# A change to a kernel

A Trainium2 kernel in Tile. Each change is traced through the code before it is run; then its result is given, and at the end why.

## The kernel

This version passes the check below. Parts that the changes do not touch are left out, as marked.

~~~python
from contextlib import ExitStack
import math
import concourse.bass as bass
import concourse.tile as tile
from concourse import mybir
from concourse.masks import make_identity
from concourse._compat import with_exitstack
F32 = mybir.dt.float32
F32R = mybir.dt.float32r
I32 = mybir.dt.int32
BF16 = mybir.dt.bfloat16
AF = mybir.ActivationFunctionType
ALU = mybir.AluOpType
P = 128
EG = 7
SLOTS = 64
class EdgePlan:
    def __init__(self, n_nodes, n_tiles, n_free, nb):
# ... lines 19 to 23 left out
        for j in range(n_tiles):
            lo = max((n for n in range(n_nodes) if edge_of(n, 1) <= j * P), default=0)
            hi = min((n for n in range(n_nodes) if edge_of(n, -1) > j * P + P - 1), default=n_nodes)
            window.append((lo, hi))
# ... lines 28 to 41 left out
        for k in range(self.groups):
# ... lines 43 to 51 left out
            self.of_sum.setdefault(bs, []).append(unit)
    def row(self, node):
        return node // self.each * P + node % self.each
class Plan:
# ... lines 56 to 59 left out
    def op(self, engine, us, fn, after=(), take=(), give=(), lag=0.08, rank=None, order=False, level=None, at=0.0):
        o = Plan.Op()
        o.engine, o.us, o.fn, o.take, o.give, o.lag, o.rank, o.level = engine, us, fn, list(take), list(give), lag, rank, level
        o.least = at
        if engine == "PE":
            o.lag = max(lag, self.behind)
        o.after = [(a, a.us if order and a.engine == engine else a.us + (0.0 if a.engine == engine == "PE" else a.lag))
                   for a in after if a is not None]
        o.n, o.at, o.nexts = len(self.ops), None, []
        for a, _ in o.after:
            a.nexts.append(o)
        self.ops.append(o)
        return o
    def emit(self):
        for o in reversed(self.ops):
            o.tail = o.us + o.lag + max((b.tail for b in o.nexts), default=0.0)
# ... lines 76 to 80 left out
    def times(self):
# ... lines 82 to 85 left out
        while left:
# ... lines 87 to 90 left out
            for o in left:
                if o.least > t + 1e-6 or free.get(o.engine, 0.0) > t + 1e-6 or any(buffers[k] < o.take.count(k) for k in o.take):
                    continue
                if any(a.at is None or a.at + d > t + 1e-6 for a, d in o.after):
# ... lines 95 to 97 left out
            for o in can.values():
                if any(buffers[k] < o.take.count(k) for k in o.take):
                    continue
                o.at = t
                for k in o.take:
                    buffers[k] -= 1
                back += [(t + o.us + o.lag, k) for k in o.give]
                free[o.engine] = t + o.us
                left.remove(o)
                order.append(o)
            if not can:
                times = [e[0] for e in back] + list(free.values()) + [o.least for o in left]
                times += [max(a.at + d for a, d in o.after) for o in left
                          if o.after and all(a.at is not None for a, _ in o.after)]
                t = min(x for x in times if x > t + 1e-6)
        return order
@with_exitstack
def gnn_layer(ctx, tc, x, edges, edge_groups, firsts, fourths, windows, w_self, w_rel, w_ffn1, w_ffn2, brel_in, rows_in, cols_in, out, n_edges):
    nc = tc.nc
    N, D = out.shape
    R = w_rel.shape[0]
    F = w_ffn1.shape[1]
    NT = edges.shape[2]
    NB = -(-N // P)
    NP = NB * P
# ... lines 123 to 128 stand in the diff
    OUTER = ep.dense
    inner = ep.inner
    B0 = inner[0]
    ND = len(OUTER)
    INNER = len(inner)
    SL = windows.shape[1] // 4
    GROUP0, GROUPS = ep.group0, ep.groups
    assert list(ep.order) == list(range(NB))
    PE, DVE, ACT, POOL, SP = (getattr(mybir.EngineType, n) for n in ("PE", "DVE", "Activation", "Pool", "SP"))
    const = ctx.enter_context(tc.tile_pool(name="const", bufs=1))
    work = ctx.enter_context(tc.tile_pool(name="work", bufs=4))
    dram = ctx.enter_context(tc.tile_pool(name="dram", bufs=1, space=bass.MemoryType.DRAM))
    ps = ctx.enter_context(tc.tile_pool(name="ps", bufs=8, space=bass.MemoryType.PSUM))
    ROWS = 51
    def row(name, dtype=F32, shape=(P, D)):
        return const.tile(list(shape), dtype, tag="row", name=name, bufs=ROWS)
    def bank(name, shape=(P, D), dtype=F32):
        return ps.tile(list(shape), dtype, tag="ps", name=name)
# ... lines 147 to 160 left out
    early, late, hot = Carved("w1", KD * F), Carved("rows", 4 * D), Carved("w2", KF * D)
    xs = const.tile([P, NB, D], F32, tag="xs", name="xs")
    ed = const.tile([P, 4, NT], I32, name="ed")
    brel = const.tile([P, D], F32, name="brel")
    brel_4 = const.tile([P, D], F32R, name="brel_4")
    cols = const.tile([P, KF + 2 * KD], F32, name="cols")
    bf1, g1_T, b1_T = cols[:, :KF], cols[:, KF:KF + KD], cols[:, KF + KD:]
    bself_bc, bf2_bc = row("bself"), row("bf2")
    first_of_tile = early.take(NT, dtype=I32)
    def load_x(to, b0, b1):
        nc.sync.dma_start(to[:, b0:b1, :], bass.AP(tensor=x.tensor, offset=x.offset + b0 * NG * D,
                                                   ap=[[D, P], [NG * D, b1 - b0], [1, D]]))
    def load_rows(to, i0, i1):
        nc.sync.dma_start(to, bass.AP(tensor=rows_in.tensor, offset=rows_in.offset + i0 * D,
                                      ap=[[0, P], [1, (i1 - i0) * D]]))
    raw = {}
    def load_w(r, k):
        raw[r, k] = row(f"w_{r}_{k}")
        w = w_self if r == R else w_rel[r]
        nc.sync.dma_start(raw[r, k], w[k * P:(k + 1) * P, :])
    nc.scalar.dma_start(xs[:, 0, D // 2:], x[:P, D // 2:])
    nc.sync.dma_start(xs[:, 0, :D // 2], x[:P, :D // 2])
    load_w(0, 0)
    load_x(xs, 1, 2)
    nc.sync.dma_start(first_of_tile, firsts)
    for k in range(1, KD):
        load_w(0, k)
    load_x(xs, 2, 3)
    load_x(xs, 3, NB)
    zeros = row("zeros", BF16, (P, 2 * D))[:, :D]
    nc.vector.memset(zeros, 0.0)
    ident = const.tile([P, P], F32, name="ident")
    make_identity(nc, ident)
# ... lines 194 to 217 left out
    grid = const.tile([P, NG, TB], BF16, name="grid")
    keys = const.tile([P, HB, TP], BF16, name="keys")
    lows = [hot.take(UNIT // TB, P, TB, dtype=BF16) for _ in range(2)]
    highs = [hot.take(UNIT // TP, 3 * HB, TP, dtype=BF16) for _ in range(2)]
    eqs = const.tile([P, UNIT // TP, HB, TP], BF16, name="eqs")
    def node_constants():
# ... lines 224 to 227 left out
        for b in range(NB):
            n = ep.size[b]
            nc.vector.tensor_scalar(node_f[:n, b:b + 1], place[:n], float(ep.first[b]), None, op0=ALU.add)
            if b in inner:
                nc.vector.tensor_scalar(xw[:n, 0, b - B0:b - B0 + 1], place[:n], float(b * P), None, op0=ALU.add)
    def hot_constants():
        nc.gpsimd.iota(keys, pattern=[[1, HB], [0, TP]], base=0, channel_multiplier=0,
                       allow_small_or_imprecise_dtypes=True)
        for t in lows:
            nc.gpsimd.memset(t[:, :, NG:NG + 1, :], 1.0)
            nc.gpsimd.memset(t[:, :, NG + 1:, :], 0.0)
        nc.gpsimd.iota(grid, pattern=[[1, NG], [0, TB]], base=0, channel_multiplier=0,
                       allow_small_or_imprecise_dtypes=True)
    def row_constants():
        nc.gpsimd.iota(node_row, pattern=[[1, NP]], base=0, channel_multiplier=0,
                       allow_small_or_imprecise_dtypes=True)
    def aggregate(st, name):
        n = st.shape[0]
        t = work.tile([P, 4], F32, tag="mv", name=f"mv_{name}", bufs=6)
        nc.vector.bn_aggr(t[:n, 0:2], st)
        nc.vector.tensor_scalar(t[:n, 2:3], t[:n, 1:2], EPS, None, op0=ALU.add)
        return t[:n]
    def root(t):
        n = t.shape[0]
        nc.gpsimd.tensor_tensor(t[:, 3:4], t[:, 2:3], half[:n], op=ALU.pow)
    def turn(in_, name, k0=0, k1=KD):
        p = bank(f"tp_{name}", (P, KD, P))
        for k in range(k0, k1):
# ... lines 256 to 262 stand in the diff
        return const.tile([P, KD, P], dtype, tag="T1", name=f"{name}_{b}")
    def by_block(tiles):
        return [tiles[b // 2][:, :, b % 2 * P:(b % 2 + 1) * P] for b in range(NB)]
    hT = by_block([turned_tile(b, "hT") for b in range(0, NB, 2)])
    table = dram.tile([R * NP, D], F32, name="table")
    kept = {}
    def bias_rows():
        n = (P - NG) * D
        nc.sync.dma_start(bass.AP(tensor=table.tensor, offset=table.offset + NG * D, ap=[[NP * D, R], [P * D, NB], [1, n]]),
                          bass.AP(tensor=brel_in.tensor, offset=brel_in.offset, ap=[[n, R], [0, NB], [1, n]]))
    def new_rows(c):
        kept[c] = row(f"m_{c}")
        nc.sync.dma_start(kept[c][NG:NG + 1, :], brel_in[c // NB:c // NB + 1, :D])
    def store_rows(c):
        row0, n = c * P, NG // 16 * 16
        nc.sync.dma_start(table[row0:row0 + n, :], kept[c][:n])
        nc.sync.dma_start(table[row0 + n:row0 + NG, :], kept[c][n:NG])
    fl = const.tile([P, 3, NT], F32, name="fl")
    src_f, dst_f, typ_f = fl[:, 0, :], fl[:, 1, :], fl[:, 2, :]
    wgt = ed[:, 3, :].bitcast(F32)
# ... lines 283 to 287 left out
    def set_limits(a):
        j0 = 0
        for j in range(1, NT + 1):
            if j == NT or limits[j][a] != limits[j0][a]:
                nc.gpsimd.memset(lim[:, a, j0:j], float(limits[j0][a]))
# ... lines 293 to 295 left out
    def blocks_of(out, of):
        nc.vector.tensor_scalar(out, of, 1.0 / NG, 0.5 / NG - 0.5, op0=ALU.mult, op1=ALU.add)
        nc.vector.tensor_scalar(out, out, NEAR, None, op0=ALU.add)
        nc.vector.tensor_scalar(out, out, -NEAR, None, op0=ALU.add)
    def edge_columns():
        nc.vector.tensor_copy(fl, ed[:, 0:3, :])
        blocks_of(shift, fl[:, 0:2, :])
        nc.vector.scalar_tensor_tensor(dst_mod, shift[:, 1, :], -float(NG), dst_f, op0=ALU.mult, op1=ALU.add)
        nc.vector.scalar_tensor_tensor(fl[:, 0:2, :], shift, float(P - NG), fl[:, 0:2, :], op0=ALU.mult, op1=ALU.add)
        nc.vector.scalar_tensor_tensor(row_i, typ_f, float(NP), src_f, op0=ALU.mult, op1=ALU.add)
    cnt = const.tile([P, 1], F32, name="cnt")
    def count_outside():
# ... lines 308 to 310 left out
        nc.vector.scalar_tensor_tensor(cnt, x_valid, -4.0, cnt, op0=ALU.mult, op1=ALU.add)
    def total_outside():
        pcnt = bank("pcnt")
        nc.tensor.matmul(pcnt[0:1, 0:1], cnt, ones, start=True, stop=False)
        nc.tensor.matmul(pcnt[0:1, 0:1], x_missing, ones, start=False, stop=True)
        nc.vector.tensor_scalar(n_out, pcnt[0:1, 0:1], 4.0 * n_edges, None, op0=ALU.add)
# ... lines 317 to 319 left out
    before = const.tile([P, 4, NB], F32, name="before")
# ... lines 321 to 329 left out
    def rows_of(table_, at, to, a, e):
        for b in range(a, e):
            nc.gpsimd.indirect_dma_start(out=to(b), out_offset=None, in_=table_[:, :],
                                         in_offset=bass.IndirectOffsetOnAxis(ap=at[:, b:b + 1], axis=0))
    def find_tiles(a, e):
# ... lines 335 to 337 left out
        nc.vector.tensor_scalar(at_f[:, 0, a:e], before[:, 0, a:e], -1.0, 0.0, op0=ALU.add, op1=ALU.max)
# ... lines 339 to 341 left out
    def find_windows(a, e):
        nc.vector.tensor_copy(ends[:, a:e, :N4], dst_4[:, a:e])
        before_node(before[:, 1, :], ends[:, a:e, :N4], N4, a, e)
        nc.vector.scalar_tensor_tensor(before[:, 1, a:e], at_f[:, 0, a:e], float(N4), before[:, 1, a:e],
                                       op0=ALU.mult, op1=ALU.add)
        nc.vector.tensor_scalar(at_f[:, 1, a:e], before[:, 1, a:e], -1.0, 0.0, op0=ALU.add, op1=ALU.max)
# ... lines 348 to 369 left out
    def slot_fields():
# ... lines 371 to 375 left out
        nc.vector.scalar_tensor_tensor(low, block, -float(NG), src_, op0=ALU.mult, op1=ALU.add)
        nc.vector.tensor_copy(fields[:, :, 0], both(low))
        nc.vector.scalar_tensor_tensor(fields[:, :, 1, 0], typ_, float(NB), block, op0=ALU.mult, op1=ALU.add)
# ... lines 379 to 388 left out
    Q = P // 4
    HALF = slice(2 * Q, P)
    def load_brel():
        for q in range(4):
            nc.sync.dma_start(brel[q * Q:q * Q + R], brel_in[:, :D])
    def low_brel():
        nc.vector.tensor_sub(brel_4[HALF], brel[HALF], brel_4[HALF].bitcast(F32))
    deg = const.tile([P, INNER, R], F32, name="deg")
    def relation_degrees():
        typ_ = found[:, :INNER, :SL]
        of = slot_f.rearrange("p q b s -> p (q b s)")[:, :INNER * R * SL].rearrange("p (b r s) -> p b r s", b=INNER, r=R)
        nc.vector.tensor_copy(typ_, win[:, ND:, 2, :])
        for r in range(R):
            nc.vector.scalar_tensor_tensor(of[:, :, r, :], typ_, float(r), slot_w[:, ND:], op0=ALU.is_equal, op1=ALU.mult)
        nc.vector.reduce_sum(deg, of, axis=mybir.AxisListType.X)
        nc.vector.tensor_copy(deg_4[:, :, :, :R], deg.unsqueeze(2).to_broadcast([P, INNER, 4, R]))
    def turn_degrees(box):
        p = box["p"] = bank("deg_t")
        for n in range(INNER):
            nc.tensor.transpose(p[:, n * P:(n + 1) * P], deg_4[:, n].rearrange("p q r -> p (q r)"), ident)
    def high_degrees(box):
        box["p"] = box["p"][:, :INNER * P].rearrange("r (n p) -> r n p", p=P)
        nc.scalar.copy(deg_T, box["p"])
    def low_degrees(box):
        for q in (1, 3):
            at = slice(q * Q, (q + 1) * Q)
            nc.vector.tensor_sub(deg_T[at], box["p"][at], deg_T[at].bitcast(F32))
    def first_edges():
        before_node(before[:, 2, :], ends_w[:, ND:, 0:4], 4, ND, NB)
        nc.vector.scalar_tensor_tensor(before[:, 2, ND:], at_f[:, 1, ND:], 4.0, before[:, 2, ND:], op0=ALU.mult, op1=ALU.add)
        g = xw[:, 1, :]
        nc.vector.tensor_scalar(g, before[:, 2, ND:], -(GROUP0 * P + (EG - 1) / 2), 1.0 / EG, op0=ALU.add, op1=ALU.mult)
        nc.vector.tensor_scalar(g, g, NEAR, None, op0=ALU.add)
        nc.vector.tensor_scalar(g, g, -NEAR, 0.0, op0=ALU.add, op1=ALU.max)
        nc.vector.tensor_scalar(x_group, g, float(GROUPS * P), None, op0=ALU.min)
# ... lines 424 to 428 left out
    def first_columns():
        nc.vector.tensor_copy(x_cols, x_edges[:, :, :, 0:3])
        blocks_of(x_step, x_cols[:, :, :, 0:2])
        nc.vector.scalar_tensor_tensor(x_cols[:, :, :, 0:2], x_step, float(P - NG), x_cols[:, :, :, 0:2], op0=ALU.mult, op1=ALU.add)
        nc.vector.scalar_tensor_tensor(x_row, x_cols[:, :, 1:, 2], float(NP), x_cols[:, :, 1:, 0], op0=ALU.mult, op1=ALU.add)
# ... lines 434 to 444 left out
    def group_columns():
# ... lines 446 to 449 left out
        nc.vector.scalar_tensor_tensor(inside, d, float((inner[-1] + 1) * P), wgt_g, op0=ALU.is_lt, op1=ALU.mult)
        nc.vector.scalar_tensor_tensor(inside, d, float(B0 * P), inside, op0=ALU.is_ge, op1=ALU.mult)
# ... lines 452 to 455 left out
    def turn_fields(d, box):
        p = box["p"] = bank(f"tf_{d}", (P, 5, P), BF16)
        for f in range(5):
            nc.tensor.transpose(p[:, f, :], fields[:, d, f].rearrange("p h s -> p (h s)"), ident_b)
    def copy_fields(d, box):
        t = turned_fields[d] = const.tile([P, 5, SL], BF16, tag="turned", name=f"turned_{d}", bufs=3)
        for h in range(2):
            nc.scalar.copy(t[h * SL:(h + 1) * SL], box["p"][h * SL:(h + 1) * SL, :, h::2])
    def slot_hots(d, u):
# ... lines 465 to 467 left out
        def pairs(f):
            return of[:, f].rearrange("p (a t) -> p a t", t=TP).unsqueeze(2).to_broadcast([P, np_, HB, TP])
        nc.vector.tensor_tensor(low[:, :, :NG, :],
                                of[:, 0].rearrange("p (a t) -> p a t", t=TB).unsqueeze(2).to_broadcast([P, nb_, NG, TB]),
                                grid.unsqueeze(1).to_broadcast([P, nb_, NG, TB]), op=ALU.is_equal)
        nc.vector.tensor_tensor(eqs, pairs(1), keys.unsqueeze(1).to_broadcast([P, np_, HB, TP]), op=ALU.is_equal)
        for a in range(3):
            nc.vector.tensor_mul(high[:, :, a * HB:(a + 1) * HB, :], eqs, pairs(2 + a))
        return low, high
    def slot_sums(d, u, q, low, high):
# ... lines 478 to 480 left out
        p = bank(f"bank_{d}_{u}_{q}")
# ... lines 482 to 487 left out
    def empty_sums(d, u, q, p):
        n0 = 2 * (u * UNIT + q * QT)
        nc.vector.tensor_reduce(
            sums_w[OUTER[d]][:NG + 1, :, n0:n0 + 2 * QT].rearrange("p c (t h) -> p t h c", h=2),
            p[:NG + 1, :QT * 3 * HB].rearrange("p (t a h c) -> p t h c a", t=QT, a=3, h=2),
            axis=mybir.AxisListType.X, op=ALU.add)
    PARTS = ()
    ORDER = (0, 1, 2, 3, R)
    MS = 10
    WARM = 10
    GATHER = 1.25
    LAND = 3.2
    SLACK = 1.2
    LATER = 0.3
    G = 4
    X_AT = [3.55, 5.4, 9.0, 10.7, 10.7]
    W_AT = [4.3, 6.7, 7.4, 8.4]
    FIRSTS_AT = 6.0
    units = [(d, u) for d in range(ND) for u in range(SL // UNIT)]
    together = [[b, b + 1] for b in range(0, NB - 1, 2)] + [[NB - 1]]
    plan = Plan(dict(ps=8, add=3, acc=1, one=2, oh=3, low=2, raw=6, row=ROWS - 7, ms=MS, es=6, ow=4, gT=6), free=dict(SP=9.0), behind=0.6)
    op = plan.op
    at_ = {}
# ... lines 511 to 517 stand in the diff
            nc.tensor.matmul(p, zeros[:, :P], zeros, start=True, stop=True)
    warmed = op("PE", 1.25 + 0.427 * WARM, warm, rank=(0, 0), take=["ps"], give=["ps", "row"])
    stats, turned_h, z_made, root_x, mv_x = {}, {}, {}, {}, {}
    def x_stats(i):
        parts = 2 if i == 0 else 1
        st = work.tile([P, parts, 6], F32, tag="bn", name=f"st_x{i}", bufs=4)
        w = D // parts
        for h in range(parts):
            nc.vector.bn_stats(st[:, h, :], xs[:, i, h * w:(h + 1) * w])
        mv_x[i] = const.tile([P, 4], F32, name=f"mv_x{i}")
        nc.vector.bn_aggr(mv_x[i][:, 0:2], st)
    def x_norm(i):
        nc.vector.tensor_scalar(z[:, i, :], xs[:, i, :], mv_x[i][:, 0:1], 0.0, op0=ALU.subtract, op1=ALU.max)
        nc.vector.tensor_scalar(mv_x[i][:, 2:3], mv_x[i][:, 1:2], EPS, None, op0=ALU.add)
    def x_norm_first(k):
        c = slice(k * P, (k + 1) * P)
        nc.vector.tensor_scalar(z[:, 0, c], xs[:, 0, c], mv_x[0][:, 0:1], 0.0, op0=ALU.subtract, op1=ALU.max)
        if k == KD - 1:
# ... lines 536 to 541 stand in the diff
            pieces = [op("DVE", 0.2 if k < KD - 1 else 0.26, lambda k=k: x_norm_first(k), after=[s], rank=(0, 0, k)) for k in range(KD)]
            z_made[i] = pieces[-1]
        else:
            pieces = [op("DVE", 0.5, lambda i=i: x_norm(i), after=[s], rank=(0, i))]
            z_made[i] = pieces[0]
        root_x[i] = op("POOL", 0.55, lambda i=i: x_root(i), after=[z_made[i]], rank=(0, i))
        for n, m in enumerate(pieces):
            k0, k1 = (n, n + 1) if i == 0 else (0, KD)
            p = {}
            t = op("PE", 0.2 if i == 0 else 0.48, lambda i=i, k0=k0, k1=k1, p=p: p.update(p=turn(z[:, i, :], f"h{i}_{k0}", k0, k1)),
# ... lines 552 to 606 stand in the diff
        s = op("DVE", 0.3 + 0.4 * n, lambda a=a, e=e: find_tiles(a, e), after=[consts], rank=(q, 0), at=FIRSTS_AT if a == 0 else 12.0)
        s = op("POOL", 1.27 * n, lambda a=a, e=e: rows_of_tiles(a, e), after=[s], rank=(q, 0), lag=3.2)
        s = op("DVE", 1.2, lambda a=a, e=e: find_windows(a, e), after=[s], rank=(q, 1))
        s = op("POOL", 1.27 * n, lambda a=a, e=e: rows_of_windows(a, e), after=[s], rank=(q, 1), lag=4.0)
        made[a] = op("DVE", 1.2, lambda a=a, e=e: slot_weights(a, e), after=[s], rank=(q, 2))
    ib = op("DVE", 0.2, lambda: nc.vector.tensor_copy(ident_b, ident), rank=(0.25, 0))
    fields_made = op("DVE", 4.0, slot_fields, after=[made[0]], rank=(0.3, 3))
    columns = op("DVE", 2.5, edge_columns, after=[ed_at], rank=(1.0, 0))
    degrees = op("DVE", 1.0, slot_degrees, after=[made[ND]], rank=(1.0, 1))
    by_relation = op("DVE", 1.9, relation_degrees, after=[made[ND], fields_made], rank=(1.0, 2))
    box = {}
    t = op("PE", 0.15, lambda box=box: turn_degrees(box), after=[by_relation], take=["ps"], rank=(1.5, 0))
    t = op("ACT", 0.4, lambda box=box: high_degrees(box), after=[t], rank=(1.5, 0))
    degrees_turned = op("DVE", 0.6, lambda box=box: low_degrees(box), after=[t], give=["ps"], rank=(1.0, 2))
    groups_made = op("DVE", 1.4, group_columns, after=[columns], rank=(1.0, 3))
    xf = op("DVE", 1.3, first_edges, after=[made[ND]], rank=(1.0, 4))
    xf = op("POOL", 2.1, load_first_edges, after=[xf], rank=(0.6, 1), lag=2.8)
# ... lines 624 to 629 stand in the diff
        t = op("PE", 0.4, lambda d=d, box=box: turn_fields(d, box), after=[fields_made, ib], take=["ps"], rank=(1, d))
        turned_f.append(op("ACT", 0.6, lambda d=d, box=box: copy_fields(d, box), after=[t], give=["ps"], rank=(0.9, d)))
    summed, h = {}, None
    for i, (d, u) in enumerate(units):
        box = {}
        needs = [z_made[NB - 1]] if d == 2 else []
        h = op("DVE", 2.75, lambda d=d, u=u, box=box: box.update(hots=slot_hots(d, u)),
               after=[h, turned_f[d], hot_consts], take=["low"], rank=(3, i), lag=1.0)
        for q in range(UNIT // QT):
            mm = op("PE", 0.33, lambda d=d, u=u, q=q, box=box: box.update({q: slot_sums(d, u, q, *box["hots"])}),
                    after=[h, *needs], take=["ps"], give=["low"] if q == UNIT // QT - 1 else [], lag=0.25, rank=(1.8, i, q))
            summed[d] = op("DVE", 0.57, lambda d=d, u=u, q=q, box=box: empty_sums(d, u, q, box[q]), after=[mm], give=["ps"],
                           rank=(0.7, i, q))
    hots_done = mm
    w1_sb, w2_sb, rows = [], [], []
    def load_w1(k):
        if not w1_sb:
            w1_sb.append(const.tile([P, KD, F], F32, tag="w1", name="w1_sb"))
        nc.sync.dma_start(w1_sb[0][:, k:k + 2], w_ffn1[k * P:(k + 2) * P, :].rearrange("(k p) f -> p k f", p=P))
    def load_w2(k):
        if not w2_sb:
            w2_sb.append(const.tile([P, KF, D], F32, tag="w2", name="w2_sb"))
        nc.sync.dma_start(w2_sb[0][:, k:k + 4], w_ffn2[k * P:(k + 4) * P, :].rearrange("(k p) n -> p k n", p=P))
    def load_late_rows():
        rows.append(const.tile([P, 4, D], F32, tag="rows", name="late_rows"))
        load_rows(rows[0], 0, 4)
# ... lines 656 to 664 stand in the diff
        at_["outside"] = nc.values_load(n_out[0:1, 0:1], min_val=0, max_val=8 * P * NT)
    acc = {}
    adds = {b: [] for b in range(NB)}
    of_sum = ep.of_sum
    x_late = {}
    def gather(j, ms):
        ms[j] = row(f"ms_{j}")
        nc.gpsimd.indirect_dma_start(
            out=ms[j], out_offset=None, in_=table[:, :],
            in_offset=bass.IndirectOffsetOnAxis(ap=row_i[:, j:j + 1], axis=0))
    def first_row(j, ms, box):
        box["sum"] = bank(f"ea_{j}")
        nc.scalar.activation(box["sum"], ms[j], AF.Copy, scale=wgt[:, j:j + 1])
    def high(j, box):
        box["high"] = row(f"eh_{j}", F32R)
        nc.scalar.copy(box["high"], box["sum"])
# ... lines 681 to 685 left out
    def row_added(j, ms, box, parts):
        k, q = divmod(j - GROUP0, EG)
        to = box["sum"]
        if q == EG - 1 and not parts:
            to = row(f"es_{j}")
        nc.vector.scalar_tensor_tensor(to, ms[j], wgt_g[:, k, q - 1:q], box["sum"], op0=ALU.mult, op1=ALU.add)
# ... lines 692 to 700 left out
    def edge_sum(bs, k, q, last, ohs, box):
        first = k == 0
        if first:
            acc[bs] = bank(f"acc{bs[0]}_{len(bs)}")
            if len(bs) == 1:
                nc.tensor.matmul(acc[bs], deg_T[:, bs[0] - B0, :], brel_4, start=True, stop=False)
                first = False
        if "low" in box:
            nc.tensor.matmul(acc[bs], ohs[0][:, q, :], box["high"], start=first, stop=False)
            nc.tensor.matmul(acc[bs], ohs[0][:, q, :], box["low"], start=False, stop=last)
        else:
            nc.tensor.matmul(acc[bs], ohs[0][:, q, :].bitcast(F32), box["sum"], start=first, stop=last)
    def add_first(b, q, ms):
        nc.vector.scalar_tensor_tensor(z[:, b, :], ms[-b, q], x_on[:, b - B0, q:q + 1], z[:, b, :], op0=ALU.mult, op1=ALU.add)
    def gather_first(b, q, ms):
        ms[-b, q] = row(f"ms_first{b}_{q}")
# ... lines 717 to 719 left out
    def add_to(b, of, rows_):
        nc.vector.scalar_tensor_tensor(z[rows_, b, :], of()[rows_, :], rdeg[rows_, b:b + 1], z[rows_, b, :],
                                       op0=ALU.mult, op1=ALU.add)
    H = P // 2
    ms = {}
    g_last, g_before, n = None, None, 0
    all_stored = [stored[r, i] for r in range(R) for i in range(NB)]
    for bs, units_ in of_sum.items():
        m, k0 = None, 0
        for b in inner:
            if bs == ((b, b + 1) if b < inner[-1] else (b,)):
                for q in range(EG - 1):
                    g_last = op("POOL", GATHER, lambda b=b, q=q: gather_first(b, q, ms), after=[g_last, first_ready, *all_stored],
                                take=["ms", "row"], lag=LAND, order=True, rank=(1, n))
                    adds[b].append(op("DVE", 0.67, lambda b=b, q=q: add_first(b, q, ms), after=[g_last, own[b]],
                                      give=["ms", "row"], rank=(2, n)))
        for k, unit in enumerate(units_):
            box, got = {}, []
            rank = (1, n)
            if k % G == 0:
                k0 = k
# ... lines 741 to 747 stand in the diff
                            order=True, rank=rank)
                got.append(g_last)
                n += 1
            h = None
            parts = parted(bs, k, units_)
            for q, (j, g) in enumerate(zip(unit, got)):
                whole = q == len(unit) - 1
                if q == 0:
                    h = op("ACT", 0.69, lambda j=j, box=box: first_row(j, ms, box), after=[g],
                           take=["add", "ps"], give=["ms", "row"], rank=rank)
                else:
                    h = op("DVE", 0.68, lambda j=j, box=box, parts=parts: row_added(j, ms, box, parts), after=[g, h, groups_made],
                           take=["row", "es"] if whole and not parts else [],
                           give=["ms", "row"] + (["add", "ps"] if whole and not parts else []), lag=LATER, rank=(2, n))
                    if whole and parts:
                        h = op("ACT", 0.6, lambda j=j, box=box: high(j, box), after=[h], take=["es", "row"], rank=rank)
                        h = op("DVE", 0.62, lambda j=j, box=box: low(j, box), after=[h], take=["es", "row"], give=["add", "ps"], rank=(0.5, n), lag=0.8)
            end = unit is units_[-1]
            m = op("PE", (0.47 if parts else 0.87) + (0.24 if k == 0 and len(bs) == 1 else 0.0),
                   lambda bs=bs, k=k, q=k - k0, end=end, ohs=ohs, box=box: edge_sum(bs, k, q, end, ohs, box),
                   after=[h, hots_op, m, degrees_turned, brel_split], take=["acc", "ps"] if k == 0 else [],
                   give=["es", "row"] * (1 + parts) + (["oh", "row"] if unit is some[-1] else []), lag=0.25, rank=(1.2, n))
        for q, b in enumerate(bs):
            half_ = slice(0, P) if len(bs) == 1 else slice(H, P) if q == 0 else slice(0, H)
            m = op("DVE", 0.67, lambda b=b, bs=bs, half_=half_: add_to(b, lambda: acc[bs], half_),
                   after=[m, own[b]], give=["acc", "ps"] if b == bs[-1] else [], rank=(0.5, n))
            adds[b].append(m)
    def chunk_sum(b, c, first, last):
        if first:
            acc[b,] = bank(f"acc{b}")
        nc.tensor.matmul(acc[b,], sums_w[b][:NG + 1, c, :], kept[c][:NG + 1], start=first, stop=last)
    m = {b: None for b in OUTER}
    i = 0
    for d, b in enumerate(OUTER):
        for c in range(NC):
            first, last = c == 0, c == NC - 1
            m[b] = op("PE", 0.86, lambda b=b, c=c, first=first, last=last: chunk_sum(b, c, first, last),
                      after=[m[b], summed[d], made_row[c // NB, c % NB]], take=["one", "ps"] if first else [], rank=(3, 0.01 * i),
                      give=["row"] if d == ND - 1 else [], lag=0.25)
            if i == 30:
                t = op("PE", 0.1, total_outside, after=[m[b], counted, first_ready], take=["ps"], give=["ps"], lag=2.0, rank=(3, 0.305))
            if i == 45:
                op("PE", 0.1, read_outside, after=[t, m[b]], rank=(3, 0.455))
            i += 1
        adds[b].append(op("DVE", 0.67, lambda b=b: add_to(b, lambda: acc[b,], slice(0, P)), after=[m[b], own[b], degrees], give=["one", "ps"],
                          rank=(0.4, b)))
    def load_x_again():
        x_late["x"] = const.tile([P, NB, D], F32, tag="xs", name="x_late")
        load_x(x_late["x"], 0, NB)
    x_at = op("SP", 4.5, load_x_again, after=[m[OUTER[-1]]], rank=(2, 0), lag=2.2)
    shifted = {b: op("POOL", 1.25, lambda b=b: nc.gpsimd.tensor_add(x_late["x"][:, b, :], x_late["x"][:, b, :], b2_bc()),
                     after=[x_at, rows_at], rank=(2, b)) for b in range(NB)}
# ... lines 800 to 804 left out
    def normed(b):
        ow["x1", b] = row(f"x1_{b}")
        t = ow["t", b]
        nc.vector.tensor_scalar(ow["x1", b], z[:, b, :], t[:, 0:1], t[:, 3:4], op0=ALU.subtract, op1=ALU.mult)
    def turn_x1(b, box):
        box["p"] = turn(ow["x1", b], f"x1_{b}")
    def copy_x1(to, at, p):
        n = at.stop - at.start
        for k in range(KD):
            nc.scalar.activation(to[:, k, at], p[:, k, :n], AF.Identity, bias=b1_T[:, k:k + 1], scale=g1_T[:, k:k + 1])
# ... lines 815 to 819 left out
    for blocks in together:
        n = 0
        for b in blocks:
            place_of[b] = slice(n, n + ep.size[b])
# ... lines 824 to 829 left out
    for b in range(NB):
        box = {}
        s = op("DVE", 0.95, lambda b=b: block_stats(b), after=adds[b], rank=(0.4, b))
        s = op("POOL", 0.6, lambda b=b: root(ow["t", b]), after=[s], rank=(-1, b))
        s = op("DVE", 0.42, lambda b=b: normed(b), after=[s], take=["row", "ow"], rank=(0.4, b))
        t = op("PE", 0.46, lambda b=b, box=box: turn_x1(b, box), after=[s], take=["ps"], rank=(1,), lag=0.4)
        turned[b] = op("ACT", 1.25, lambda b=b, box=box: copy_x1(new_x1T(b), place_of[b], box["p"]),
                       after=[t, cols_at, *(used[R, a] for blocks in together if b in blocks for a in blocks)], give=["ps"], rank=(0.8, b))
        eng, us, rank = ("DVE", 0.62, (2.5, b)) if b in OUTER else ("POOL", 1.25, (1.5, b))
        e = nc.vector if eng == "DVE" else nc.gpsimd
        r1 = op(eng, us, lambda b=b, e=e: scaled_z(b, e), after=[s, rows_at], rank=rank)
        residual[b] = op(eng, us, lambda b=b, e=e: shifted_z(b, e), after=[r1, t, b1_ready], give=["row", "ow"], rank=rank)
    def store_block(b, o, c):
        n, at = ep.size[b], ep.first[b]
        whole = n if n == P else n // 16 * 16
        (nc.sync if c.start == 0 else nc.scalar).dma_start(out[at:at + whole, c], o[:whole, c])
        if whole < n:
            (nc.scalar if c.start == 0 else nc.sync).dma_start(out[at + whole:at + n, c], o[whole:n, c])
    class Forward:
        def __init__(self, name, x1T_of, sizes):
            self.name, self.x1T, self.at, n = name, x1T_of, [], 0
            for s in sizes:
                self.at.append(slice(n, n + s))
                n += s
            self.n, self.pu, self.gT = n, {}, {}
        def up(self, f):
            if f % 2 == 0:
                t = row(f"gT_{self.name}_{f}", F32, (P, 2, 2 * P))
                self.gT.update({f: t[:, 0], f + 1: t[:, 1]})
            p = self.pu[f] = bank(f"pu_{self.name}_{f}")
            for k in range(KD):
                nc.tensor.matmul(p[:, :self.n], w1_sb[0][:, k, f * P:(f + 1) * P], self.x1T()[:, k, :self.n],
                                 start=(k == 0), stop=(k == KD - 1))
        def act(self, f):
            nc.scalar.activation(self.gT[f][:, :self.n], self.pu[f][:, :self.n], AF.Gelu, bias=bf1[:, f:f + 1])
        def down(self, i, p, f0, f1, c):
            at = self.at[i]
# ... lines 867 to 904 left out
    for blocks in together:
        last = blocks == together[-1]
# ... lines 907 to 914 left out
        for i, b in enumerate(blocks):
# ... lines 916 to 918 left out
            for h, c in enumerate(s_.cuts):
                w = (c.stop - c.start) / D
                for f0 in range(0, KF, step):
                    d = op("PE", 0.87 * w * step, lambda i=i, h=h, f0=f0, c=c, f_=f_, s_=s_, step=step:
                           f_.down(i, s_.p[h] if f0 else s_.new_p(h), f0, f0 + step, c),
                           after=gel[f0:f0 + step] + [d, behind, *w2_at], take=["ps"] if f0 == 0 else [],
                           give=["gT", "row"] * (step // 2) if h == len(s_.cuts) - 1 and b == blocks[-1] else [],
# ... lines 926 to 1031 left out
_COLS = ["L0_gnn_b_ffn1", "L0_gnn_ln1_g", "L0_gnn_ln1_b"]
_OUTS = [((625, 512), "float32")]
def kernel(**inputs):
# ... lines 1035 to 1042 left out
    def tiled(v, fill):
        v = _np.concatenate([v, _np.full(nt * P - n_edges, fill, v.dtype)])
        v = v.reshape(nt, P).copy()
        at = slice(ep.group0, ep.group0 + EG * ep.groups)
# ... lines 1047 to 1062 left out
    edges = _np.ascontiguousarray(_np.stack([
# ... lines 1064 to 1066 left out
    brel = _np.pad(a["L0_gnn_b_rel"], ((0, 0), (0, (P - ep.each - 1) * a["x"].shape[1])))
    rows = _np.concatenate([a[k].reshape(-1) for k in _ROWS])[None]
    cols = _np.ascontiguousarray(_np.concatenate([a[k].reshape(-1) for k in _COLS]).reshape(-1, P).T)
    arrays, args = {}, []
    for name, v in [("x", x), ("edges", edges), ("edge_groups", edge_groups), ("firsts", firsts), ("fourths", fourths),
                    ("windows", windows), *((k, a[k]) for k in _WS), ("brel", brel), ("rows", rows), ("cols", cols)]:
        arrays[f"in_{name}_dram"] = v
        args.append(nc.dram_tensor(f"in_{name}_dram", v.shape, mybir.dt.from_np(v.dtype), kind="ExternalInput").ap())
    for i, (shape, dtype) in enumerate(_OUTS):
        dt = mybir.dt.from_np(_np.dtype(dtype))
        args.append(nc.dram_tensor(f"out_{i}_dram", shape, dt, kind="ExternalOutput").ap())
# ... lines 1078 to 1081 left out
~~~

## The check

Each version is built for the chip and then run in the instruction-level simulator with its race detector on. The run must end, and the outputs must be finite and agree with the reference within bounds. A version can fail by a data race, a semaphore race, a deadlock, NaN or inf, wrong values, a read of memory that it has not written, or a refusal by the build. The simulator fills memory that was never written with NaN and refuses most reads of bytes that still belong to an earlier tile. Tile gives a tile its slot at its first write; tiles of one tag take their slots in the order in which the code first writes them, while other ready work may be reordered; a deadlock over slots is found when the kernel is built. The race detector takes semaphore waits and drains, with what follows from them, as order. Queue order serves between TensorE's matmuls and transposes, except in the row-tile case below; on another engine it does not order a compute instruction's write after an earlier compute instruction's read, whatever the distance. It also counts as data races, when nothing orders them, two engines on one PSUM bank and 32-partition quadrant, reads included; two matmuls from different row tiles of one tiling mode into one bank and quadrant; and two Pool instructions in which different Q7 cores both read or both write the same 16 partitions, the cores being counted from each operand's start partition. A wait on an engine's compute instruction covers its earlier compute instructions. Most reads of SBUF or PSUM bytes last written under another tensor's name are refused, padding included.

## Change 1, to the kernel above

~~~diff
--- before.py
+++ after.py
@@ -123,6 +123,9 @@
     KD = D // P
     KF = F // P
     EPS = 1e-5
+    BASE = 4095
+    DOWN = (1.0 - 2.0 ** -13) / BASE
+    UP = float(BASE + 1)
     ep = EdgePlan(N, NT, n_edges - N, NB)
     NG = ep.each
     NC = R * NB
@@ -256,7 +259,7 @@
             nc.tensor.transpose(p[:, k, :], in_[:, k * P:(k + 1) * P], ident)
         return p
     z = const.tile([P, NB, D], F32, name="z")
-    rx = const.tile([P, NB, 1], F32, name="rx")
+    rx = const.tile([P, NB, 2], F32, name="rx")
     def turned_tile(b, name, dtype=F32):
         if b < NB - 1:
             return const.tile([P, KD, 2 * P], dtype, tag="T", name=f"{name}_{b}", bufs=NB // 2)
@@ -511,7 +514,7 @@
     op("ACT", 1.3, lambda: nc.scalar.activation(gelu_of, ones, AF.Gelu), rank=(0, 0))
     consts = op("POOL", 1.0, node_constants, rank=(0, 0))
     hot_consts = op("POOL", 2.9, hot_constants, rank=(0.5, 0))
-    op("POOL", 0.7, row_constants, after=[hot_consts], rank=(3, 0), at=9.0)
+    node_rows = op("POOL", 0.7, row_constants, after=[hot_consts], rank=(1, 0), at=9.0)
     def warm():
         p = bank("warm")
         for _ in range(WARM):
@@ -536,6 +539,7 @@
             nc.vector.tensor_scalar(mv_x[0][:, 2:3], mv_x[0][:, 1:2], EPS, None, op0=ALU.add)
     def x_root(i):
         nc.gpsimd.tensor_tensor(rx[:, i, 0:1], mv_x[i][:, 2:3], half, op=ALU.pow)
+        nc.gpsimd.tensor_scalar(rx[:, i, 1:2], rx[:, i, 0:1], float(BASE), 1.0, op0=ALU.mult, op1=ALU.mult)
     for i in range(NB):
         s = op("DVE", 0.95 if i == 0 else 0.8, lambda i=i: x_stats(i), rank=(0, i), at=X_AT[i], lag=0.0)
         if i == 0:
@@ -552,55 +556,14 @@
                    after=[m], take=["ps"], rank=(0, i), lag=0.3)
             turned_h[i, k1] = op("ACT", 0.2 + 0.1 * (k1 - k0), lambda i=i, k0=k0, k1=k1, p=p: nc.scalar.copy(hT[i][:, k0:k1], p["p"][:, k0:k1]),
                                  after=[t], give=["ps"], rank=(0, i))
-    w_at = {}
-    for n, r in enumerate(ORDER):
-        for k in range(KD):
-            if r == 0:
-                w_at[r, k] = op("DMA", 0.0, None, at=W_AT[k])
-            else:
-                w_at[r, k] = op("SP", 0.95, lambda r=r, k=k: load_w(r, k), take=["raw", "row"], lag=2.2, rank=(1, n))
-        if n == 1:
-            ed_at = op("SP", 1.3, lambda: nc.sync.dma_start(ed, edges), rank=(1, 0.5), lag=2.2)
-            brel_at = op("SP", 0.3, load_brel, rank=(1, 2.2), lag=2.2)
-            brel_high = op("ACT", 0.65, lambda: nc.scalar.copy(brel_4, brel), after=[brel_at], rank=(2, 0))
-            brel_split = op("DVE", 0.65, low_brel, after=[brel_high], rank=(2, 0))
-            op("SP", 0.4, bias_rows, rank=(1, 3.2))
-            bself_at = op("SP", 0.9, lambda: load_rows(bself_bc, 5, 6), rank=(1, 3.3), lag=2.2)
-            bf2_at = op("SP", 0.9, lambda: load_rows(bf2_bc, 4, 5), rank=(1, 4.4), lag=2.2)
-            cols_at = op("SP", 0.1, lambda: nc.sync.dma_start(cols, cols_in), rank=(1, 4.5), lag=2.2)
-    def added_ident(k):
-        nc.vector.tensor_add(raw[R, k][:, k * P:(k + 1) * P], raw[R, k][:, k * P:(k + 1) * P], ident)
-    ident_w = [op("DVE", 0.2, lambda k=k: added_ident(k), after=[w_at[R, k]], rank=(0.8, k)) for k in range(KD)]
-    def product(i, r, k0, k1, box):
-        if k0 == 0:
-            box["p"] = bank(f"pt_{r}_{i}")
-        for k in range(k0, k1):
-            nc.tensor.matmul(box["p"], hT[i][:, k, :], raw[r, k], start=(k == 0), stop=(k == KD - 1))
-    def evict(i, r, box):
-        c = r * NB + i
-        new_rows(c)
-        nc.scalar.activation(kept[c][:NG], box["p"][:NG], AF.Copy, scale=rx[:NG, i, 0:1])
-    def own_row(i, box):
-        nc.vector.scalar_tensor_tensor(z[:, i, :], box["p"], rx[:, i, 0:1], bself_bc, op0=ALU.mult, op1=ALU.add)
-    own, stored, made_row, used = {}, {}, {}, {}
-    for n, r in enumerate(ORDER):
-        for i in range(NB):
-            box, m = {}, None
-            last = i == NB - 1
-            for k0, k1 in ((0, 2), (2, 4)) if (r, i) != (0, 0) else [(k, k + 1) for k in range(KD)]:
-                needs = [w_at[r, k] for k in range(k0, k1)] if r != R else [ident_w[k] for k in range(k0, k1)]
-                needs += [turned_h[j] for j in turned_h if j[0] == i and (i or j[1] <= k1)]
-                m = op("PE", 0.86 * (k1 - k0), lambda i=i, r=r, k0=k0, k1=k1, box=box: product(i, r, k0, k1, box),
-                       after=[m, *needs], take=["ps"] if k0 == 0 else [],
-                       give=["raw", "row"] * (k1 - k0) if last else [], rank=(2 if r != R else 2.5, n, i, k0), lag=0.3)
-            used[r, i] = m
-            if r < R:
-                e = made_row[r, i] = op("ACT", 0.69, lambda i=i, r=r, box=box: evict(i, r, box), after=[m, root_x[i]], take=["row"], give=["ps"],
-                                        rank=(1, n, i))
-                stored[r, i] = op("SP", 0.95, lambda c=r * NB + i: store_rows(c), after=[e], rank=(0.8, n, i), lag=2.5)
-            else:
-                own[i] = op("DVE", 0.68, lambda i=i, box=box: own_row(i, box), after=[m, bself_at, root_x[i]],
-                            give=["ps"] + (["row"] if last else []), rank=(0.6, n, i))
+    ed_at = op("SP", 1.3, lambda: nc.sync.dma_start(ed, edges), rank=(1, 0.5), lag=2.2)
+    brel_at = op("SP", 0.3, load_brel, rank=(1, 2.2), lag=2.2)
+    brel_high = op("ACT", 0.65, lambda: nc.scalar.copy(brel_4, brel), after=[brel_at], rank=(2, 0))
+    brel_split = op("DVE", 0.65, low_brel, after=[brel_high], rank=(2, 0))
+    op("SP", 0.4, bias_rows, rank=(1, 3.2))
+    bself_at = op("SP", 0.9, lambda: load_rows(bself_bc, 5, 6), rank=(1, 3.3), lag=2.2)
+    bf2_at = op("SP", 0.9, lambda: load_rows(bf2_bc, 4, 5), rank=(1, 4.4), lag=2.2)
+    cols_at = op("SP", 0.1, lambda: nc.sync.dma_start(cols, cols_in), rank=(1, 4.5), lag=2.2)
     made = {}
     for a, e in ((0, ND), (ND, NB)):
         n, q = e - a, 0.3 if a == 0 else 0.9
@@ -624,6 +587,97 @@
     first_ready = op("DVE", 2.4, first_columns, after=[xf, groups_made, degrees], rank=(1.0, 5))
     lims = op("POOL", 1.2, lambda: (set_limits(0), set_limits(1)), rank=(2, 0), at=9.0)
     counted = op("DVE", 1.3, count_outside, after=[columns, degrees, lims], rank=(1.0, 6))
+    searched = [fields_made, by_relation, first_ready, counted, degrees]
+    def late_after(r):
+        return searched if r == R else []
+    w_at, x_high, x_low, x_between, x_split = {}, {}, {}, {}, {}
+    w_high, w_low, w_between, spare = {}, {}, {}, []
+    def high_x(i):
+        x_high[i] = row(f"hh_{i}", F32R, (P, KD, P))
+        nc.scalar.activation(x_high[i], hT[i], AF.Copy, scale=DOWN)
+    def unit_x(i):
+        x_low[i] = row(f"hl_{i}", F32R, (P, KD, P))
+        nc.scalar.activation(x_low[i], x_high[i].bitcast(F32), AF.Copy, scale=UP)
+    def between_x(i):
+        x_between[i] = row(f"hd_{i}", F32R, (P, KD, P))
+        nc.vector.tensor_sub(x_between[i], hT[i], x_low[i].bitcast(F32))
+    def low_x(i):
+        nc.vector.scalar_tensor_tensor(x_low[i], hT[i], UP / BASE, x_low[i].bitcast(F32), op0=ALU.mult, op1=ALU.subtract)
+    def place_w(r, k, name):
+        if r != R:
+            return row(f"{name}_{r}_{k}", F32R)
+        if not spare:
+            spare.append(const.tile([P, 2, KD, D], F32R, tag="w1", name="w_spare"))
+        return spare[0][:, 0 if name == "wl" else 1, k]
+    def high_w(r, k):
+        w_high[r, k] = row(f"wh_{r}_{k}", F32R)
+        nc.scalar.activation(w_high[r, k], raw[r, k], AF.Copy, scale=DOWN * UP)
+    def unit_w(r, k):
+        w_low[r, k] = place_w(r, k, "wl")
+        nc.scalar.activation(w_low[r, k], w_high[r, k].bitcast(F32), AF.Copy, scale=1.0 / UP)
+    def between_w(r, k):
+        w_between[r, k] = place_w(r, k, "wd")
+        nc.gpsimd.tensor_sub(w_between[r, k], w_high[r, k].bitcast(F32), raw[r, k])
+    def low_w(r, k):
+        nc.gpsimd.tensor_sub(w_low[r, k], w_low[r, k].bitcast(F32), w_between[r, k].bitcast(F32))
+    def added_ident(k):
+        w = raw[R, k][:, k * P:(k + 1) * P]
+        nc.vector.tensor_add(w, w, ident)
+    for n, r in enumerate(ORDER):
+        for k in range(KD):
+            if r == 0:
+                w_at[r, k] = op("DMA", 0.0, None, at=W_AT[k])
+            else:
+                a = op("SP", 0.95, lambda r=r, k=k: load_w(r, k), take=["raw", "row"], lag=2.2, rank=(1, n))
+                if r == R:
+                    a = op("DVE", 0.2, lambda k=k: added_ident(k), after=[a], rank=(0.8, k))
+                own_rows = ["row"] if r != R else []
+                a = op("ACT", 0.62, lambda r=r, k=k: high_w(r, k), after=[a], take=["row"], rank=(1.5, n, k))
+                b = op("ACT", 0.62, lambda r=r, k=k: unit_w(r, k), after=[a, *late_after(r)], take=own_rows, rank=(1.5, n, k))
+                a = op("POOL", 1.27, lambda r=r, k=k: between_w(r, k), after=[a, *late_after(r)], take=own_rows, give=["raw", "row"], rank=(1.5, n, k))
+                w_at[r, k] = op("POOL", 1.27, lambda r=r, k=k: low_w(r, k), after=[a, b], rank=(1.5, n, k))
+    def product(i, r, k0, k1, box):
+        if k0 == 0:
+            box["p"] = bank(f"pt_{r}_{i}")
+        for k in range(k0, k1):
+            if r == 0:
+                pairs = [(hT[i], raw[r, k])]
+            else:
+                pairs = [(x_high[i], w_high[r, k]), (x_between[i], w_between[r, k]), (x_low[i], w_low[r, k])]
+            for n, (x_, w_) in enumerate(pairs):
+                nc.tensor.matmul(box["p"], x_[:, k, :], w_, start=(k == 0 and n == 0), stop=(k == KD - 1 and n == len(pairs) - 1))
+    def root_of(i, r):
+        return slice(0, 1) if r == 0 else slice(1, 2)
+    def evict(i, r, box):
+        c = r * NB + i
+        new_rows(c)
+        nc.scalar.activation(kept[c][:NG], box["p"][:NG], AF.Copy, scale=rx[:NG, i, root_of(i, r)])
+    def own_row(i, box):
+        nc.vector.scalar_tensor_tensor(z[:, i, :], box["p"], rx[:, i, root_of(i, R)], bself_bc, op0=ALU.mult, op1=ALU.add)
+    own, stored, made_row, used = {}, {}, {}, {}
+    for n, r in enumerate(ORDER):
+        for i in range(NB):
+            box, m = {}, None
+            last = i == NB - 1
+            for k0, k1 in ((0, 2), (2, 4)) if (r, i) != (0, 0) else [(k, k + 1) for k in range(KD)]:
+                needs = [w_at[r, k] for k in range(k0, k1)]
+                needs += [turned_h[j] for j in turned_h if j[0] == i and (i or j[1] <= k1)] if r == 0 else [x_split[i]]
+                m = op("PE", (0.88 if r == 0 else 0.66) * (k1 - k0), lambda i=i, r=r, k0=k0, k1=k1, box=box: product(i, r, k0, k1, box),
+                       after=[m, *needs], take=["ps"] if k0 == 0 else [],
+                       give=(["raw", "row"] if r == 0 else ["row", "row", "row"] if r != R else ["row"]) * (k1 - k0) if last else [], rank=(2 if r != R else 2.5, n, i, k0), lag=0.3)
+            used[r, i] = m
+            if r == 0:
+                a = op("ACT", 0.6, lambda i=i: high_x(i), after=[turned_h[i, KD]], take=["row"], rank=(1.2, i))
+                a = op("ACT", 0.6, lambda i=i: unit_x(i), after=[a], take=["row"], rank=(1.2, i))
+                a = op("DVE", 0.69, lambda i=i: between_x(i), after=[a], take=["row"], rank=(0.8, i))
+                x_split[i] = op("DVE", 0.75, lambda i=i: low_x(i), after=[a], rank=(0.8, i))
+            if r < R:
+                e = made_row[r, i] = op("ACT", 0.69, lambda i=i, r=r, box=box: evict(i, r, box), after=[m, root_x[i]], take=["row"], give=["ps"],
+                                        rank=(1, n, i))
+                stored[r, i] = op("SP", 0.95, lambda c=r * NB + i: store_rows(c), after=[e], rank=(0.8, n, i), lag=2.5)
+            else:
+                own[i] = op("DVE", 0.68, lambda i=i, box=box: own_row(i, box), after=[m, bself_at, root_x[i]],
+                            give=["ps", "row", "row", "row"] + (["row"] if last else []), rank=(0.6, n, i))
     turned_f = []
     for d in range(ND):
         box = {}
@@ -656,9 +710,8 @@
     def late_row(i):
         return rows[0][:, i]
     g1_bc, b1_bc, g2_bc, b2_bc = (lambda i=i: late_row(i) for i in range(4))
-    found_all = [fields_made, by_relation, first_ready, counted, degrees]
-    rows_at = op("SP", 3.6, load_late_rows, after=found_all, rank=(3, 0), lag=2.2)
-    w1_at = [op("SP", 3.6, lambda k=k: load_w1(k), after=found_all, rank=(2, k), lag=2.2) for k in range(0, KD, 2)]
+    rows_at = op("SP", 3.6, load_late_rows, after=searched, rank=(3, 0), lag=2.2)
+    w1_at = [op("SP", 3.6, lambda k=k: load_w1(k), after=[used[R, NB - 1]], rank=(2, k), lag=2.2) for k in range(0, KD, 2)]
     w2_at = [op("SP", 3.6, lambda k=k: load_w2(k), after=[hots_done], rank=(2.5, k), lag=2.2) for k in range(0, KF, 4)]
     b1_ready = op("DVE", 0.62, lambda: nc.vector.tensor_add(b1_bc(), b1_bc(), bf2_bc), after=[rows_at, bf2_at], rank=(0.6, 9), give=["row"])
     def read_outside():
@@ -741,7 +794,7 @@
                 some = units_[k:k + G]
                 ohs = [None]
                 hots_op = op("DVE", 0.17 * len(some) + 0.03, lambda bs=bs, some=some, ohs=ohs: edge_hots(bs, some, ohs),
-                             after=[g_before, columns], take=["oh", "row"], rank=(0.5, n))
+                             after=[g_before, columns, node_rows], take=["oh", "row"], rank=(0.5, n))
             for j in unit:
                 g_before = g_last
                 g_last = op("POOL", GATHER, lambda j=j: gather(j, ms), after=[g_last, columns, *all_stored], take=["ms", "row"], lag=LAND,
~~~

### Trace

1. Hunks in order.
- Constants `BASE = 4095`, `DOWN`, `UP = 4096`.
- `rx` widens to `[P, NB, 2]`.
- `row_constants` is named `node_rows`, with a new rank.
- `x_root` gains a Pool `tensor_scalar` into `rx[:, i, 1:2]`.
- The weight and product block moves down; the side loads stay.
- New block: F32R tiles `hh`, `hl`, `hd`, `wh`, `wl`, `wd` on tag "row" (51 slots), `w_spare` on tag "w1", three matmuls per k for r ≠ 0, new take/give counts.
- `load_w1` now follows `used[R, NB - 1]`.
- `hots_op` follows `node_rows`.

2. Sizes. D = 512, so KD = 4. N = 625, so NB = 5 and NG = 125. `ORDER` gives R = 4 and NC = 20. Each new row tile is `(P, KD, P)` or `(P, D)` at 4 bytes, 2 KiB per partition, one "row" slot. `w_spare` is 2·4·512·4 = 16 KiB. `load_w2` steps k by 4, so F ≥ 512; `w1_sb` is 4·F·4 bytes, at least 16 KiB once F ≥ 1024. The value of F is not printed.

3. Algebra. Let X = hT, B = 4095, U = 4096, e = 2^-13.
- a = `x_high` ≈ X(1−e)/B. `x_low` first holds U·a.
- `x_between` = X − U·a, call it δ. `low_x` gives X·U/B − U·a = δ + X/B.
- h = `w_high` ≈ W(1−e)U/B. `w_between` = h − W, call it β. `low_w` gives h/U − β.
- Sum: a·h + δβ + (δ + X/B)(h/U − β) = a·h + δh/U + Xh/(BU) − Xβ/B.
- δh/U = Xh/U − a·h, so the sum is Xh(1/U + 1/(BU)) − Xβ/B = Xh/B − Xβ/B = XW/B.
- `rx[:, i, 1:2]` is root × 4095, and `root_of` picks column 1 for r ≠ 0. For r = 0 the pair is `(hT[i], raw[r, k])` with column 0.

The identity holds for any rounding of a and h, and scaling by U is exact. Only the rounding of the small terms remains.

4. Operand legality. ACT and DVE writes to F32R tiles match `high` and `low_brel` in form, and both matmul operands are F32R in each new pair. `between_w` and `low_w` write F32R from Pool, all in SBUF, all from partition 0. Whether Pool may write float32r, the Trainium skill does not say, so this stays a risk and not a finding. `raw` stays F32, so the SP loads do not cast.

5. Flags. `start=(k == 0 and n == 0)` is true only for the first of 12 matmuls, and `stop` only at k = 3, n = 2. Each `pt_r_i` is its own bank, all 128×512. One group per bank.

6. Writers before readers. `high_x` follows `turned_h[i, KD]`, the last copy for i = 0 (k1 = 4) on the same engine. `unit_x` writes `x_low` before `between_x` reads it, and `low_x` overwrites it after. `low_w` has `after=[a, b]`, covering `between_w` and `unit_w`. `added_ident` precedes `high_w` for r = R. `x_split[i]` is defined in the r = 0 pass, before r = 1 looks it up. Every new name is fully written first.

7. Pool neighbours. The new `tensor_scalar` reads `rx[:, i, 0:1]` just written by the `pow`; `low_w` reads what `between_w` wrote. All operands span partitions 0 to 127, so core k handles partitions 16k to 16k+15 in each, and no cross-core case arises. Both dependencies run through tiles, so Tile places the waits.

8. Row accounting. For r = 1 to 3 each k takes 4 (raw, wh, wl, wd); `between_w` gives 1 and the last product gives 3 per k. For r = R it takes raw and wh, and gives 1 + 1. Each i takes 3 for the x parts and `own_row` gives 3. Balanced. The "raw" count is also returned once per load. Are gives earlier than the true last read? `raw[r, k]` is last read by `between_w`, the x parts by the r = R product, which precedes `own[i]`. The modelled count never frees a slot ahead of its last reader.

9. Does the plan run out of rows? The budget is 51 − 7 = 44. The 7 are `bself`, `bf2`, `zeros` and four `raw[0, k]`, all returned later.
- `kept[c]` is given back only at `d == ND - 1` of `chunk_sum`, in order of c, after `summed[d]`.
- The x parts hold 15 until `own[i]`.
- r = 3 needs 15 + 12 + up to 4 raw, plus kept up to 20: 47 to 51 at worst. By then `zeros` and `raw[0]` have returned, so 49 are countable; `bself` and `bf2` hold the other two.
- Early loads are capped by raw = 6, but `between_w` returns raw at once, so splits can run ahead. A greedy fill is possible: 15 x parts, 5 kept, and 12 each for r = 1 and 2 make 44, leaving 5 for r = 3 loads.
- Can it stall for good? Products for r = 1 take no row, only "ps". The last one (i = 4) returns 12, but `evict` needs a row to return its bank. Five banks for five blocks fit within 8, so product (1, 4) can run with no evict done, unless other holders fill "ps".
- r = 1 weights rank ahead of later ones (`(1, n)`, `(1.5, n, k)`).
- After r = 3, without `hots_op` and the gathers: 15 + 20 kept + 2 + 4 wh + raw = 41 to 45, within 51. Placing `wl` and `wd` for R in `w_spare` keeps this lower.

The count is tight, but no certain stall follows from the printed lines.

10. Tag "w1" has one slot with three tenants: `early`, `w_spare`, `w1_sb`. `w_spare` is first written by `unit_w` or `between_w`, both `after=... *late_after(r)`, which is `searched`, the same list that gated `load_w1` before. `w1_sb` now follows `used[R, NB - 1]`. Is that the last reader of `w_spare`? The products for i = 0 to 4 have ranks `(2.5, n, i, k0)`, share the weights, and `x_split` is long done, so i = 4 comes last. A cycle would need `searched` to depend on r = R products. Its members depend on the index search and `made`, not on `own`. What else is carved from `early` is in left-out lines. `node_row` may live elsewhere, since `edge_hots` reads it after `searched`.

11. Removed block. Its waits (`w_at`, `ident_w`, `turned_h`, `root_x`, `bself_at`) all reappear, `ident_w` folded into the `w_at` chain. `copy_x1` reuses tag "T" after `used[R, a]`; the last readers of `hT` are now `low_x`, earlier still. `node_rows` only adds order.

12. Weighing. The algebra closes exactly, the counts balance, and no fault is certain from the printed lines. Possible faults, in order met: a build refusal of the Pool float32r write, then a slot stall on "row". The riskiest new access is the first write of `w_spare` into the "w1" slot, closed by `*late_after(r)` and by `after=[used[R, NB - 1]]`. The version is expected to pass.

Verdict before the run: it passes the check (chance of passing: 62 in 100).

### Result

The version passed the check.

## Why change 1 passed

A near version read memory that it had not written, or went out of bounds:

~~~text
RuntimeError: Attempt to read data for sbuf tensor node_row_113 (id: 36) accessed memory that's uninitialized
~~~

From that version to this one:

~~~diff
--- before.py
+++ after.py
@@ -515,5 +515,5 @@
     consts = op("POOL", 1.0, node_constants, rank=(0, 0))
     hot_consts = op("POOL", 2.9, hot_constants, rank=(0.5, 0))
-    op("POOL", 0.7, row_constants, after=[hot_consts], rank=(3, 0), at=9.0)
+    node_rows = op("POOL", 0.7, row_constants, after=[hot_consts], rank=(1, 0), at=9.0)
     def warm():
         p = bank("warm")
@@ -795,5 +795,5 @@
                 ohs = [None]
                 hots_op = op("DVE", 0.17 * len(some) + 0.03, lambda bs=bs, some=some, ohs=ohs: edge_hots(bs, some, ohs),
-                             after=[g_before, columns], take=["oh", "row"], rank=(0.5, n))
+                             after=[g_before, columns, node_rows], take=["oh", "row"], rank=(0.5, n))
             for j in unit:
                 g_before = g_last
~~~

The weak spot is `node_row`. Its one printed writer is the `iota` in `row_constants`. `Plan` emits ops in its modelled time order, and Tile draws dependencies from that traced order, so a read traced before the write is not made to wait for it. The first half of this rule comes from `times`, which returns the ops in that order; the lines of `emit` that run them are left out. The message shows the effect: `node_row_113` "accessed memory that's uninitialized".

The message does not name the reader. It is likely `edge_hots`, whose body is left out. For the first `hots_op`, `g_before` is still `None`, so in the near version `after=[g_before, columns]` held it behind `columns` alone.

The original kernel has those same lines. It was likely protected only by timing, with Pool free soon after `at=9.0`. The change adds `between_w` and `low_w` on Pool: 24 ops of 1.27 for r = 1 to 3, 30.48 in modelled time, at rank `(1.5, n, k)`. They likely go ahead of `rank=(3, 0)`; the selection lines are left out.

`after=[g_before, columns, node_rows]` puts the `iota` before every `hots_op` on any plan. `rank=(1, 0)` likely only moves it earlier. Either edit alone: not run.

The trace in hindsight. The trace reached the pass partly for the wrong reason. Step 12 named `w_spare` as riskiest, and step 11 passed over the edge that guards `node_row` with "`node_rows` only adds order". The algebra of step 3, the flags of step 5 and the counts of step 8 recount correctly. Step 8's "never frees a slot ahead of its last reader" and step 10's "so i = 4 comes last" rest for the weights on rank, whose selection lines are left out: no `after` orders the products of different i.

Step 10, "`edge_hots` reads it after `searched`", is false: `hots_op` follows `g_before`, `columns` and `node_rows`, and `g_before` is `None` at first.

Step 11, "the last readers of `hT` are now `low_x`", is incomplete: the r = 0 product also reads `hT[i]`, and no `after` orders it against `low_x`.

Step 2's NG = 125 rested on left-out lines; step 10 says itself that what else `early` holds is not printed.

The result settles two doubts: the build accepts Pool's float32r writes, and "row" does not stall. On the chip: not run.

To carry over. When a change adds work to an engine in a kernel whose own planner sets the emission order, check each low-priority constant writer on that engine. Its readers must follow it through `after`, directly or through other ops, not rely on modelled timing.
